# A change to a kernel

A Trainium2 kernel in raw Bass. Each change is traced through the code before it is run; then its result is given, and at the end why.

## The inputs

From the reference program:

~~~python
kernel_name = 'mk_xattn_ffn_d2_seqx_r8_2cc354'
~~~

The reference program's inputs, by name, type and shape:

~~~text
x: float32 [2, 512, 128]
ctx_1024: float32 [2, 77, 128]
L0_xattn_Wq: float32 [128, 128]
L0_xattn_bq: float32 [128]
L0_xattn_Wk: float32 [128, 128]
L0_xattn_bk: float32 [128]
L0_xattn_Wv: float32 [128, 128]
L0_xattn_bv: float32 [128]
L0_xattn_scale: float32 [1, 1, 128]
L0_ffn_Wr: float32 [8, 128]
L0_ffn_W1: float32 [8, 512, 128]
L0_ffn_W2: float32 [8, 128, 256]
L1_xattn_Wq: float32 [128, 128]
L1_xattn_Wkv: float32 [128, 256]
L1_ffn_W1: float32 [512, 128]
L1_ffn_b1: float32 [512]
L1_ffn_W2: float32 [128, 512]
L1_ffn_b2: float32 [128]
~~~

## The kernel

This version passes the check below. Parts that the changes do not touch are left out, as marked.

~~~python
import concourse.bass as bass
from concourse import mybir
from contextlib import ExitStack
import numpy as np
P = 128
B, N_TOK, C = 2, 512, 128
CTX = 77
HEADS = 16
HEAD_DIM = C // HEADS
EXPERTS, FFN = 8, 256
TILES = N_TOK // P
CHUNKS_PER_EXPERT = FFN // P
CHUNKS = EXPERTS * CHUNKS_PER_EXPERT
FF1 = 4 * C
FF1_CHUNKS = FF1 // P
KV_COLS = C + HEADS
W2_LAG = 3
CATCH_UP = 11
TAIL_WARM = [14, 6, 12, 4, 6]
WARM = [4, 0, 9, 2, 8, 2]
RAW = 4
FOCUS_EPS = 1e-6
LN_EPS = 1e-5
PACK = {}
_at = 0
for _name, _width in (("scale_bq", 2), ("ctxT", B * CTX), ("Wkv0", 2 * C), ("ident", C), ("Wq0", C),
                      ("Wkv1", 2 * C), ("Wq1T", C), ("WrT", EXPERTS), ("b1", FF1_CHUNKS), ("b2", 1),
                      ("kv_mask", KV_COLS), ("iota", EXPERTS)):
    PACK[_name] = (_at, _at + _width)
    _at += _width
PACK_COLS = _at
FIRST_COLS = PACK["Wq0"][1]
ROW_COLS = B * 2 * C
def build(nc, x, pack, rows, w1, w2, ternary_w, out):
    f32, f32r, u32 = mybir.dt.float32, mybir.dt.float32r, mybir.dt.uint32
    ALU, ACT, AX = mybir.AluOpType, mybir.ActivationFunctionType, mybir.AxisListType
    ctx = ExitStack()
    with ctx:
        def sb(name, shape, dt=f32):
            return ctx.enter_context(nc.sbuf_tensor(name, shape, dt))
        def sem(name):
            return ctx.enter_context(nc.semaphore(name))
        def bank(name):
            return ctx.enter_context(nc.psum_tensor(name, [P, 512], f32))
        def per_half(name, shape, dt=f32):
            return [sb(f"{name}_{h}", shape, dt) for h in range(B)]
        small = sb("small", [P, PACK_COLS])
        row_sb = sb("row_sb", [1, ROW_COLS])
        w1_raw = sb("w1_raw", [P, RAW, 2 * FFN])
        w2_raw = sb("w2_raw", [P, RAW, CHUNKS_PER_EXPERT, C])
        tw_raw = sb("tw_raw", [P, 2, FF1])
        x_in = per_half("x_in", [P, TILES, C])
        def packed(name):
            a, b = PACK[name]
            return small[:, a:b]
# ... lines 56 to 61 left out
        tern = sb("tern", [P, 2, FF1], f32r)
# ... lines 63 to 93 left out
        LN = range(8)
# ... lines 95 to 138 left out
        yT = q_six
        SG, SW, AB, HL = 3, 3, 3, 4
# ... lines 141 to 146 left out
        gelu = [q_relu[0], q_relu[1], q_sq[0], q_sq[1]]
        gelu_hi, gelu_lo = hid_hi, hid_lo
# ... lines 149 to 153 left out
        side1 = bank("side1")
        y_ps = [spread_ps, side0]
# ... lines 156 to 160 left out
        small_in, rest_in, rows_in, tw_in = sem("small_in"), sem("rest_in"), sem("rows_in"), sem("tw_in")
# ... lines 162 to 186 left out
        xn2_hi_ready, xn2T_ready, xn2_lo_ready = sem("xn2_hi_ready"), sem("xn2T_ready"), sem("xn2_lo_ready")
        logits_ready, logits_read, gap_ready, gap_tanh_ready = (
            sem("logits_ready"), sem("logits_read"), sem("gap_ready"), sem("gap_tanh_ready"))
        route_ready, routeT_ps_ready, routeT_ready = (
            sem("route_ready"), sem("routeT_ps_ready"), sem("routeT_ready"))
        spread_ready, route_b_ready = sem("spread_ready"), sem("route_b_ready")
        gate_ready, val_ready = sem("gate_ready"), sem("val_ready")
        silu_ready, gated_ready, hid_ready = sem("silu_ready"), sem("gated_ready"), sem("hid_ready")
        hid_hi_ready, hid_lo_ready, w2_done = sem("hid_hi_ready"), sem("hid_lo_ready"), sem("w2_done")
        acc_ready, moeT_ready, moe_ps_ready, x2_ready = (
            sem("acc_ready"), sem("moeT_ready"), sem("moe_ps_ready"), sem("x2_ready"))
        xn3T_ready, score_ps_ready, s_shift_ready, s_exp_ready = (
            sem("xn3T_ready"), sem("score_ps_ready"), sem("s_shift_ready"), sem("s_exp_ready"))
        probsT_ps_ready, probsT_ready = sem("probsT_ps_ready"), sem("probsT_ready")
        att1_ps_ready, x3_ready = sem("att1_ps_ready"), sem("x3_ready")
        xn4_hi_ready, xn4_lo_ready = sem("xn4_hi_ready"), sem("xn4_lo_ready")
        ff_ps_ready, gelu_ready, gelu_hi_ready, gelu_lo_ready = (
            sem("ff_ps_ready"), sem("gelu_ready"), sem("gelu_hi_ready"), sem("gelu_lo_ready"))
        y_ps_ready, y_ready, y_stored = sem("y_ps_ready"), sem("y_ready"), sem("y_stored")
        dve_chain, act_chain, pool_chain = sem("dve_chain"), sem("act_chain"), sem("pool_chain")
        def ln_index(layer, h, which):
            return 4 * layer + 2 * h + which
        def rests(n):
            return {2: [], 3: [0], 4: [1], 5: [2, 3]}.get(n, [n - 2] if n > 5 else [])
        block = ctx.enter_context(nc.Block())
        @block.sync
        def _(sp_q):
            sp_q.dma_start(row_sb[:, :], rows).then_inc(rows_in, 16)
            sp_q.dma_start(x_in[0][:, :, :], x[0].rearrange("(p t) c -> p t c", t=TILES)).then_inc(x_loaded[0], 16)
            sp_q.dma_start(small[:, 0:FIRST_COLS], pack[:, 0:FIRST_COLS]).then_inc(small_in, 16)
            sp_q.dma_start(x_in[1][:, :, :], x[1].rearrange("(p t) c -> p t c", t=TILES)).then_inc(x_loaded[1], 16)
            sp_q.dma_start(small[:, FIRST_COLS:], pack[:, FIRST_COLS:]).then_inc(rest_in, 16)
            for e in range(EXPERTS):
                if e >= RAW:
                    sp_q.wait_ge(w_lo_ready, 2 * (e - RAW) + 2)
                sp_q.dma_start(w1_raw[:, e % RAW, :], w1[:, e, :]).then_inc(w1_in[e], 16)
                sp_q.dma_start(w2_raw[:, e % RAW, :, :], w2[:, e, :, :]).then_inc(w2_in[e], 16)
                if e == RAW - 1:
                    sp_q.dma_start(tw_raw[:, :, :], ternary_w).then_inc(tw_in, 16)
            for h in range(B):
                sp_q.wait_ge(y_ready, h + 1)
                sp_q.dma_start(out[:, h, :], yT[h][:, :]).then_inc(y_stored, 16)
            sp_q.wait_ge(y_stored, 16 * B)
        @block.gpsimd
        def _(pool):
            nc.gpsimd.memset(ones[:, :], 1.0).then_inc(ones_set, 1)
            nc.gpsimd.memset(half_power[:, :], 0.5).then_inc(powers_set, 1)
            nc.gpsimd.memset(neg_half_power[:, :], -0.5).then_inc(powers_set, 1)
            nc.gpsimd.memset(v_ones[:, :, C:KV_COLS], 1.0).then_inc(v_ones_set, 1)
            pool.wait_ge(powers_set, 2)
            def rstd(i):
                pool.wait_ge(var_ready[i], 1)
                nc.gpsimd.tensor_tensor(ln_rstd[i][:, :], ln_var[i][:, :], neg_half_power[:, 0:TILES],
                                        ALU.pow).then_inc(rstd_ready[i], 1)
            def k_root():
                pool.wait_ge(k_ratio_ready, 1)
                nc.gpsimd.tensor_tensor(k_factor[:, :], k_ratio[:, :], half_power[0:CTX, 0:B],
                                        ALU.pow).then_inc(k_factor_ready, 1)
            def q_root(h):
                pool.wait_ge(q_ratio_ready, h + 1)
                nc.gpsimd.tensor_tensor(q_inv[h][:, :], q_ratio[h][:, :], half_power[:, 0:TILES],
                                        ALU.pow).then_inc(q_inv_ready, 1)
            def w1_rest(e):
                pool.wait_ge(w_hi_ready, 2 * e + 1)
                nc.gpsimd.tensor_tensor(w1_lo[:, e, :], w1_raw[:, e % RAW, :], w1_hi[:, e, :].bitcast(f32),
                                        ALU.subtract).then_inc(w_lo_ready, 1)
            def w2_rest(e):
                pool.wait_ge(w_hi_ready, 2 * e + 2)
                nc.gpsimd.tensor_tensor(w2_lo[:, e, :, :], w2_raw[:, e % RAW, :, :], w2_hi[:, e, :, :].bitcast(f32),
                                        ALU.subtract).then_inc(w_lo_ready, 1)
            def weigh(n):
                pool.wait_ge(gated_ready, n + 1)
                pool.wait_ge(route_b_ready, n // CHUNKS_PER_EXPERT + 1)
                if n >= AB:
                    pool.wait_ge(hid_lo_ready, n - AB + 1)
                nc.gpsimd.tensor_tensor(hid[n % AB][:, :], gated[n % SW][:, :],
                                        route_b[(n // CHUNKS_PER_EXPERT) % 2][:, :],
                                        ALU.mult).then_inc(hid_ready, 1)
            def ff_round(h, c):
                k = FF1_CHUNKS * h + c
                pool.wait_ge(gelu_ready, k + 1)
                if h:
                    pool.wait_ge(y_ps_ready, h)
                else:
                    pool.wait_ge(w2_done, B * CHUNKS - HL + c + 1)
                nc.gpsimd.tensor_scalar(gelu_hi[c][:, :], gelu[c][:, :], 1.0, 0.0, ALU.mult, ALU.add).then_inc(gelu_hi_ready, 1)
            rstd(ln_index(0, 0, 0))
            w1_rest(0)
            w2_rest(0)
            k_root()
            w1_rest(1)
            w2_rest(1)
            rstd(ln_index(0, 1, 0))
            q_root(0)
# ... lines 281 to 287 left out
            for e in range(5, 8):
                w1_rest(e)
                w2_rest(e)
            for n in range(B * CHUNKS - 1):
                weigh(n)
                if n == 2:
                    q_root(1)
                if n == 7:
                    rstd(ln_index(0, 1, 1))
                if n == 22:
                    rstd(ln_index(1, 0, 0))
            rstd(ln_index(1, 1, 0))
            rstd(ln_index(1, 0, 1))
            ff_round(0, 0)
            ff_round(0, 1)
            rstd(ln_index(1, 1, 1))
            ff_round(0, 2)
            ff_round(0, 3)
            for c in range(FF1_CHUNKS):
                ff_round(1, c)
        @block.scalar
        def _(act):
            def w_hi(e):
                act.wait_ge(w1_in[e], 16)
                nc.scalar.activation(w1_hi[:, e, :], w1_raw[:, e % RAW, :], ACT.Copy).then_inc(w_hi_ready, 1)
                act.wait_ge(w2_in[e], 16)
                nc.scalar.activation(w2_hi[:, e, :, :], w2_raw[:, e % RAW, :, :], ACT.Copy).then_inc(w_hi_ready, 1)
            def softplus():
                act.wait_ge(small_in, 16)
                a, _b = PACK["scale_bq"]
                nc.scalar.activation(sp_abs[:, :], small[:, a:a + 1], ACT.Abs).then_inc(act_chain, 1)
                act.wait_ge(act_chain, 1)
                nc.scalar.activation(sp_exp[:, :], sp_abs[:, :], ACT.Exp, scale=-1.0).then_inc(act_chain, 1)
                act.wait_ge(act_chain, 2)
                nc.scalar.activation(sp_ln[:, :], sp_exp[:, :], ACT.Ln, bias=1.0).then_inc(sp_ln_ready, 1)
            def k_squares(src, dst, ready, row, done):
                act.wait_ge(ready, 1)
                for b in range(B):
                    nc.scalar.activation(dst[:, b, :], src[:, b, :], ACT.Square,
                                         accum_out=k_sums[:, row, b:b + 1]).then_inc(done, 1)
            def ctx1_reads():
                act.wait_ge(k1T_ps_ready, 1)
                nc.scalar.activation(k1T[:, :], val_ps[0][:, 0:B * CTX], ACT.Copy).then_inc(k1T_ready, 1)
                act.wait_ge(v1_ps_ready, 1)
                nc.scalar.activation(v1[:, :, :], val_ps[1][0:CTX, 0:B * C].rearrange("p (b c) -> p b c", b=B),
                                     ACT.Copy).then_inc(v1_ready, 1)
            def wqk_read():
                act.wait_ge(wqk_ps_ready, 1)
                nc.scalar.activation(wq_k1T[:, :], val_ps[0][:, 0:B * CTX], ACT.Copy).then_inc(wqk_ready, 1)
            def abs_sums():
                act.wait_ge(tw_in, 16)
                for i in range(2):
                    if i:
                        act.wait_ge(abs_ready, i)
                    nc.scalar.activation(below[:, :], tw_raw[:, i, :], ACT.Abs,
                                         accum_out=abs_sum[:, i:i + 1]).then_inc(abs_ready, 1)
            def copy_T(dst, src, i, done):
                act.wait_ge(lnT_ps_ready[i], 1)
                nc.scalar.activation(dst[:, :], src[:, :], ACT.Copy).then_inc(done, 1)
            def q_first(h):
                act.wait_ge(q_ps_ready, h + 1)
                act.wait_ge(sp_ready, 1)
                nc.scalar.activation(q_relu[h][:, :], q_ps[h][:, :], ACT.Relu, bias=bq_inv_sp[:, :],
                                     scale=inv_sp[:, :]).then_inc(q_relu_ready, 1)
            def q_square(h):
                act.wait_ge(q_relu_ready, h + 1)
                nc.scalar.activation(q_sq[h][:, :], q_relu[h][:, :], ACT.Square, bias=eps_inv_sp[:, :]).then_inc(q_sq_ready, 1)
            def q_sixth(h):
                act.wait_ge(q_cube_ready, h + 1)
                nc.scalar.activation(q_six[h][:, :], q_cube[h][:, :], ACT.Square).then_inc(q_six_ready, 1)
            def xn2_columns(h):
                if h:
                    act.wait_ge(xn2_lo_ready, h)
                    act.wait_ge(logits_ready, h)
                copy_T(xn2T, side0, ln_index(0, h, 1), xn2T_ready)
                nc.scalar.activation(xn2_hi[h][:, :], side0[:, :], ACT.Copy).then_inc(xn2_hi_ready, 1)
            def keep_att0():
                act.wait_ge(att0_ps_ready, 2)
                act.wait_ge(q_sums_ready, 2)
                for bank_sb, bank_ps, cols in zip(att0_in[1], att0_ps[1], (P + 2 * KV_COLS, 2 * KV_COLS)):
                    nc.scalar.activation(bank_sb[:, 0:cols], bank_ps[:, 0:cols], ACT.Copy).then_inc(att0_kept, 1)
            def route_tanh(h):
                act.wait_ge(gap_ready, h + 1)
                nc.scalar.activation(gap_tanh[h][:, :], gap[h][:, :], ACT.Tanh, scale=0.5).then_inc(gap_tanh_ready, 1)
            def silu(n):
                act.wait_ge(gate_ready, n + 1)
                if n >= SG:
                    act.wait_ge(gated_ready, n - SG + 1)
                nc.scalar.activation(silu_g[n % SG][:, :], gate_ps[n % 2][:, :], ACT.Silu).then_inc(silu_ready, 1)
            def read_spread(g):
                act.wait_ge(spread_ready, g + 1)
                if g >= 2:
                    act.wait_ge(hid_ready, CHUNKS_PER_EXPERT * (g - 1))
                nc.scalar.activation(route_b[g % 2][:, :], spread_ps[:, :], ACT.Copy).then_inc(route_b_ready, 1)
            def hid_round(n):
                act.wait_ge(hid_ready, n + 1)
                if n >= HL:
                    act.wait_ge(w2_done, n - HL + 1)
                nc.scalar.activation(hid_hi[n % HL][:, :], hid[n % AB][:, :], ACT.Copy).then_inc(hid_hi_ready, 1)
            def read_acc(h):
                act.wait_ge(acc_ready, h + 1)
                nc.scalar.activation(moeT[h][:, :], acc_ps[:, :], ACT.Copy).then_inc(moeT_ready, 1)
            def softmax_exp(h):
                act.wait_ge(s_shift_ready, h + 1)
                nc.scalar.activation(s_exp[h][:, :, :], s_shift[h][:, :, :], ACT.Exp,
                                     scale=float(1.0 / np.sqrt(C))).then_inc(s_exp_ready, 1)
            def read_probsT(h):
                act.wait_ge(probsT_ps_ready, h + 1)
                nc.scalar.activation(probsT[h][:, :], side1[0:CTX, :], ACT.Copy).then_inc(probsT_ready, 1)
            def ff_gelu(h, c):
                k = FF1_CHUNKS * h + c
                act.wait_ge(ff_ps_ready, k + 1)
                if h:
                    act.wait_ge(gelu_lo_ready, k - FF1_CHUNKS + 1)
                a, _b = PACK["b1"]
                nc.scalar.activation(gelu[c][:, :], ff_ps[c][:, :], ACT.Gelu,
                                     bias=small[:, a + c:a + c + 1]).then_inc(gelu_ready, 1)
            def finish_last():
                act.wait_ge(y_ps_ready, B)
                a, b = PACK["b2"]
                nc.scalar.activation(yT[B - 1][:, :], y_ps[B - 1][:, :], ACT.Identity,
                                     bias=small[:, a:b]).then_inc(y_ready, 1)
            nc.scalar.preload_act_table_set("natural_log_exp_and_others")
            softplus()
            nc.scalar.preload_act_table_set("silu_and_others")
            w_hi(0)
            copy_T(xn1T[0], side0, ln_index(0, 0, 0), xn1T_ready)
            k_squares(k_div, k_sq, k_div_ready, 0, k_sq_ready)
            q_first(0)
            k_squares(k_cube, k_six, k_cube_ready, 1, k_six_ready)
            q_square(0)
            w_hi(1)
# ... lines 420 to 434 left out
            route_tanh(0)
            for n in range(B * CHUNKS):
                if n == CHUNKS + W2_LAG:
                    read_acc(0)
                silu(n)
# ... lines 440 to 475 left out
        def _(dve):
            links = [0]
            def link(ins):
                links[0] += 1
                ins.then_inc(dve_chain, 1)
                dve.wait_ge(dve_chain, links[0])
            def ln_sums(src, i):
                for t in range(TILES):
                    last = nc.vector.bn_stats(ln_stats[i][:, t, :], src[:, t, :])
                link(last)
            def ln_var_sum(i):
                for t in range(TILES):
                    last = nc.vector.bn_aggr(ln_mv[i][:, t, :], ln_stats[i][:, t, :])
                link(last)
                nc.vector.tensor_scalar(ln_var[i][:, :], ln_mv[i][:, :, 1], LN_EPS, None, ALU.add).then_inc(var_ready[i], 1)
            def ln_begin(src, i):
                ln_sums(src, i)
                ln_var_sum(i)
            def ln_end(src, i):
                dve.wait_ge(rstd_ready[i], 1)
                for t in range(TILES):
                    nc.vector.tensor_scalar(ln_out[i][:, t, :], src[:, t, :], ln_mv[i][:, t, 0:1],
                                            ln_rstd[i][:, t:t + 1], ALU.subtract, ALU.mult).then_inc(ln_ready[i], 1)
            def softplus_end():
                dve.wait_ge(small_in, 16)
                dve.wait_ge(sp_ln_ready, 1)
                a, b = PACK["scale_bq"]
                link(nc.vector.scalar_tensor_tensor(out=sp[:, :], in0=small[:, a:a + 1], scalar=0.0, in1=sp_ln[:, :],
                                                    op0=ALU.max, op1=ALU.add))
                link(nc.vector.reciprocal(inv_sp[:, :], sp[:, :]))
                nc.vector.tensor_scalar(inv_diag[:, :], ident, inv_sp[:, :], None, ALU.mult).then_inc(inv_diag_ready, 1)
                nc.vector.tensor_scalar(eps_inv_sp[:, :], inv_sp[:, :], FOCUS_EPS, None, ALU.mult)
                nc.vector.tensor_tensor(bq_inv_sp[:, :], inv_sp[:, :], small[:, a + 1:b], ALU.mult).then_inc(sp_ready, 1)
            def keys_first():
                dve.wait_ge(kv_ps_ready, 1)
# ... lines 511 to 517 left out
            def keys_cube():
                dve.wait_ge(k_sq_ready, B)
                nc.vector.tensor_tensor(k_cube[:, :, :], k_sq[:, :, :], k_div[:, :, :], ALU.mult).then_inc(k_cube_ready, 1)
            def keys_ratio():
                dve.wait_ge(k_six_ready, B)
                link(nc.vector.reciprocal(k_rec[:, :], k_sums[:, 1, :]))
                nc.vector.tensor_tensor(k_ratio[:, :], k_sums[:, 0, :], k_rec[:, :], ALU.mult).then_inc(k_ratio_ready, 1)
            def keys_end():
                dve.wait_ge(k_factor_ready, 1)
                for b in range(B):
                    last = nc.vector.tensor_scalar(k_feat[:, b, :], k_cube[:, b, :], k_factor[:, b:b + 1], None, ALU.mult)
                last.then_inc(k_feat_ready, 1)
            def kv_mask():
                dve.wait_ge(kvh_ps_ready, 1)
                dve.wait_ge(rest_in, 16)
                nc.vector.tensor_tensor(kv_heads[:, :, :],
                                        acc_ps[:, 0:B * KV_COLS].rearrange("p (b c) -> p b c", b=B),
                                        packed("kv_mask").unsqueeze(1).broadcast_to([P, B, KV_COLS]),
                                        ALU.mult).then_inc(kvh_ready, 1)
            def select_round():
                nc.vector.tensor_tensor(select[:, :, :],
                                        ident[0:2 * EXPERTS, 0:EXPERTS].unsqueeze(2).broadcast_to([2 * EXPERTS, EXPERTS, P]),
                                        ident[0:2 * EXPERTS, EXPERTS:2 * EXPERTS].unsqueeze(2).broadcast_to([2 * EXPERTS, EXPERTS, P]),
                                        ALU.add).then_inc(select_ready, 1)
            def q_third(h):
                dve.wait_ge(q_sq_ready, h + 1)
                nc.vector.scalar_tensor_tensor(out=q_cube[h][:, :], in0=q_relu[h][:, :], scalar=eps_inv_sp[:, :],
                                               in1=q_sq[h][:, :], op0=ALU.add, op1=ALU.mult).then_inc(q_cube_ready, 1)
            def att0_begin(h):
                dve.wait_ge(q_sums_ready, h + 1)
                if h:
                    dve.wait_ge(att0_kept, 2)
                link(nc.vector.reciprocal(q_rec[h][:, :], att0_in[h][0][:, 0:TILES]))
                nc.vector.tensor_tensor(q_ratio[h][:, :], att0_in[h][0][:, TILES:2 * TILES], q_rec[h][:, :],
                                        ALU.mult).then_inc(q_ratio_ready, 1)
# ... lines 553 to 574 left out
            def xn2_rest(h):
                dve.wait_ge(xn2T_ready, h + 1)
                dve.wait_ge(xn2_hi_ready, h + 1)
                nc.vector.tensor_tensor(xn2_lo[h][:, :], xn2T[:, :], xn2_hi[h][:, :].bitcast(f32),
                                        ALU.subtract).then_inc(xn2_lo_ready, 1)
# ... lines 580 to 609 left out
            def route_T(h):
                dve.wait_ge(routeT_ps_ready, h + 1)
                nc.vector.tensor_copy(routeT[h][:, :], side1[0:2 * EXPERTS, :]).then_inc(routeT_ready, 1)
            def hidden(n):
                dve.wait_ge(val_ready, n + 1)
                dve.wait_ge(silu_ready, n + 1)
                if n >= SW:
                    dve.wait_ge(hid_ready, n - SW + 1)
                nc.vector.tensor_tensor(gated[n % SW][:, :], val_ps[n % 2][:, :], silu_g[n % SG][:, :],
                                        ALU.mult).then_inc(gated_ready, 1)
            def weigh_last(n):
                dve.wait_ge(gated_ready, n + 1)
                dve.wait_ge(route_b_ready, n // CHUNKS_PER_EXPERT + 1)
                dve.wait_ge(hid_ready, n)
                dve.wait_ge(hid_lo_ready, n - AB + 1)
                nc.vector.tensor_tensor(hid[n % AB][:, :], gated[n % SW][:, :],
                                        route_b[(n // CHUNKS_PER_EXPERT) % 2][:, :],
                                        ALU.mult).then_inc(hid_ready, 1)
            def hidden_rest(n):
                dve.wait_ge(hid_hi_ready, n + 1)
                if n >= HL:
                    dve.wait_ge(w2_done, n - HL + 1)
                nc.vector.tensor_tensor(hid_lo[n % HL][:, :], hid[n % AB][:, :], hid_hi[n % HL][:, :].bitcast(f32),
                                        ALU.subtract).then_inc(hid_lo_ready, 1)
            def thresholds():
                dve.wait_ge(abs_ps_ready, 1)
                link(nc.vector.tensor_scalar(t_scale[:, :], side0[:, 0:2], 1.0 / (FF1 * C), 1e-8, ALU.mult, ALU.max))
                nc.vector.tensor_scalar(t_hi[:, :], t_scale[:, :], 0.5, None, ALU.mult)
                link(nc.vector.tensor_scalar(t_lo[:, :], t_scale[:, :], -0.5, None, ALU.mult))
            def ternary(i):
                if i:
                    dve.wait_ge(tern_ready, i)
                link(nc.vector.tensor_scalar(below[:, :], tw_raw[:, i, :], t_lo[:, i:i + 1], None, ALU.is_lt))
                nc.vector.scalar_tensor_tensor(out=tern[:, i, :], in0=tw_raw[:, i, :], scalar=t_hi[:, i:i + 1],
                                               in1=below[:, :], op0=ALU.is_gt, op1=ALU.subtract).then_inc(tern_ready, 1)
            def add_moe(h):
                dve.wait_ge(moe_ps_ready, h + 1)
                nc.vector.tensor_tensor(x2[h][:, :, :], layer1_ps[h][:, :].rearrange("p (t c) -> p t c", t=TILES),
                                        x1[h][:, :, :], ALU.add).then_inc(x2_ready, 1)
                dve.wait_ge(x2_ready, h + 1)
            def softmax_shift(h):
                dve.wait_ge(score_ps_ready, h + 1)
                sc = layer1_ps[h][:, 0:TILES * CTX].rearrange("p (t k) -> p t k", t=TILES)
                link(nc.vector.tensor_reduce(s_max[h][:, :], sc, AX.X, ALU.max))
                nc.vector.tensor_tensor(s_shift[h][:, :, :], sc, s_max[h][:, :].unsqueeze(2).broadcast_to([P, TILES, CTX]),
                                        ALU.subtract).then_inc(s_shift_ready, 1)
            def softmax_sum(h):
                dve.wait_ge(s_exp_ready, h + 1)
                link(nc.vector.tensor_reduce(s_sum[h][:, :], s_exp[h][:, :, :], AX.X, ALU.add))
                link(nc.vector.reciprocal(s_inv[h][:, :], s_sum[h][:, :]))
            def add_att1(h):
                dve.wait_ge(att1_ps_ready, h + 1)
                for t in range(TILES):
                    nc.vector.scalar_tensor_tensor(out=x3[h][:, t, :], in0=layer1_ps[h][:, t * P:(t + 1) * P],
                                                   scalar=s_inv[h][:, t:t + 1], in1=x2[h][:, t, :],
                                                   op0=ALU.mult, op1=ALU.add).then_inc(x3_ready, 1)
                dve.wait_ge(x3_ready, TILES * (h + 1))
            def xn4_rest(h):
                dve.wait_ge(xn4_hi_ready, h + 1)
                nc.vector.tensor_tensor(xn4_lo[h][:, :], layer1_ps[h][:, :], xn4_hi[h][:, :].bitcast(f32),
                                        ALU.subtract).then_inc(xn4_lo_ready, 1)
            def ff_rest(h, c):
                k = FF1_CHUNKS * h + c
                dve.wait_ge(gelu_hi_ready, k + 1)
                nc.vector.tensor_tensor(gelu_lo[c][:, :], gelu[c][:, :], gelu_hi[c][:, :].bitcast(f32),
                                        ALU.subtract).then_inc(gelu_lo_ready, 1)
            def finish_first():
                dve.wait_ge(y_ps_ready, 1)
                a, b = PACK["b2"]
                nc.vector.tensor_scalar(yT[0][:, :], y_ps[0][:, :], small[:, a:b], None, ALU.add).then_inc(y_ready, 1)
            dve.wait_ge(x_loaded[0], 16)
            ln_begin(x_in[0], ln_index(0, 0, 0))
            softplus_end()
            ln_end(x_in[0], ln_index(0, 0, 0))
            keys_first()
            keys_cube()
            dve.wait_ge(x_loaded[1], 16)
            ln_begin(x_in[1], ln_index(0, 1, 0))
            keys_ratio()
# ... lines 689 to 701 left out
            route_weights(0)
            for n in range(B * CHUNKS):
                hidden(n)
                if n == 0:
# ... lines 706 to 738 left out
                if n == 23:
                    ln_var_sum(ln_index(1, 0, 0))
                if n == 24:
                    ln_end(x2[0], ln_index(1, 0, 0))
                if n == 29:
                    softmax_shift(0)
            weigh_last(B * CHUNKS - 1)
            hidden_rest(B * CHUNKS - 2)
            hidden_rest(B * CHUNKS - 1)
            add_moe(1)
            ln_begin(x2[1], ln_index(1, 1, 0))
            softmax_sum(0)
            add_att1(0)
            ln_end(x2[1], ln_index(1, 1, 0))
            ln_begin(x3[0], ln_index(1, 0, 1))
            softmax_shift(1)
            ln_end(x3[0], ln_index(1, 0, 1))
            softmax_sum(1)
            xn4_rest(0)
            add_att1(1)
            ln_begin(x3[1], ln_index(1, 1, 1))
            ff_rest(0, 0)
            ff_rest(0, 1)
            ln_end(x3[1], ln_index(1, 1, 1))
            ff_rest(0, 2)
            xn4_rest(1)
            ff_rest(0, 3)
            finish_first()
            for c in range(FF1_CHUNKS):
                ff_rest(1, c)
        @block.tensor
        def _(pe):
            def ln_T(dst, i):
                for t in range(TILES):
                    pe.wait_ge(ln_ready[i], t + 1)
                    last = nc.tensor.transpose(dst[:, t * P:(t + 1) * P], ln_out[i][:, t, :], ident)
                last.then_inc(lnT_ps_ready[i], 1)
            def keep_warm(ps, passes):
                for _ in range(passes):
                    nc.tensor.matmul(ps[:, 0:P], ones[:, :], ones[:, :], start=True, stop=True)
            def bias_rows():
                pe.wait_ge(rows_in, 16)
                nc.tensor.matmul(gate_ps[0][0:CTX, :], ones[0:1, 0:CTX], row_sb[:, :], start=True, stop=False)
            def inverse_row():
                pe.wait_ge(inv_diag_ready, 1)
                nc.tensor.matmul(gate_ps[1][0:CTX, 0:C], ones[:, 0:CTX], inv_diag[:, :],
                                 start=True, stop=True).then_inc(inv_row_ps_ready, 1)
            def ctx0_keys_values():
                a, b = PACK["Wkv0"]
                pe.wait_ge(small_in, 16)
                for i in range(B):
                    last = nc.tensor.matmul(gate_ps[0][0:CTX, i * 2 * C:(i + 1) * 2 * C], ctxT[:, i * CTX:(i + 1) * CTX],
                                            small[:, a:b], start=False, stop=(i == B - 1))
                last.then_inc(kv_ps_ready, 1)
            def ctx1_keys_values():
                a, _b = PACK["Wkv1"]
                pe.wait_ge(rest_in, 16)
                nc.tensor.matmul(val_ps[0][:, 0:B * CTX], small[:, a:a + C], ctxT, start=True, stop=True).then_inc(k1T_ps_ready, 1)
                for i in range(B):
                    last = nc.tensor.matmul(val_ps[1][0:CTX, i * C:(i + 1) * C], ctxT[:, i * CTX:(i + 1) * CTX],
                                            small[:, a + C:a + 2 * C], start=True, stop=True)
                last.then_inc(v1_ps_ready, 1)
            def ctx1_wq_keys():
                pe.wait_ge(k1T_ready, 1)
                nc.tensor.matmul(val_ps[0][:, 0:B * CTX], packed("Wq1T"), k1T[:, :], start=True, stop=True).then_inc(wqk_ps_ready, 1)
            def head_sums():
                pe.wait_ge(k_feat_ready, 1)
# ... lines 806 to 810 left out
                last.then_inc(kvh_ps_ready, 1)
            def q_project(h):
                pe.wait_ge(xn1T_ready, h + 1)
                if h:
                    pe.wait_ge(k_div_ready, 1)
                nc.tensor.matmul(q_ps[h][:, :], packed("Wq0"), xn1T[h][:, :], start=True, stop=True).then_inc(q_ps_ready, 1)
            def sum_squares(h):
                pe.wait_ge(q_sq_ready, h + 1)
                if h:
                    pe.wait_ge(kvh_ready, 1)
                else:
                    pe.wait_ge(xn1T_ready, 1)
                for t in range(TILES):
                    nc.tensor.matmul(att0_ps[h][0][:, t:t + 1], q_sq[h][:, t * P:(t + 1) * P], ones[:, 0:1],
                                     start=True, stop=True)
            def sum_sixths(h):
                pe.wait_ge(q_six_ready, h + 1)
                for t in range(TILES):
                    last = nc.tensor.matmul(att0_ps[h][0][:, TILES + t:TILES + t + 1], q_six[h][:, t * P:(t + 1) * P],
                                            ones[:, 0:1], start=True, stop=True)
                last.then_inc(q_sums_ready, 1)
# ... lines 832 to 864 left out
            def spread(g):
                h, e = divmod(g, EXPERTS)
                pe.wait_ge(routeT_ready, h + 1)
                pe.wait_ge(select_ready, 1)
                if g:
                    pe.wait_ge(route_b_ready, g)
                else:
                    pe.wait_ge(att0_kept, 2)
                nc.tensor.matmul(spread_ps[:, :], select[:, e, :], routeT[h][:, :], start=True, stop=True).then_inc(spread_ready, 1)
            def up(n, h, e):
                c = n % CHUNKS_PER_EXPERT
                gate, val = gate_ps[n % 2][:, :], val_ps[n % 2][:, :]
                for ps, col, done in ((gate, FFN + c * P, gate_ready), (val, c * P, val_ready)):
# ... lines 878 to 882 left out
                    pe.wait_ge(xn2_lo_ready, h + 1)
                    nc.tensor.matmul(ps, hi, xn2_lo[h][:, :], start=False, stop=True).then_inc(done, 1)
            def chunk_up(n):
                h, j = divmod(n, CHUNKS)
# ... lines 887 to 899 left out
            def downs(n):
                if n == CATCH_UP:
                    return [n - W2_LAG - 1, n - W2_LAG]
                lag = W2_LAG + 1 if n < CATCH_UP else W2_LAG
                return [n - lag] if n >= lag else []
            def chunk_down(m):
                h, j = divmod(m, CHUNKS)
                e, c = divmod(j, CHUNKS_PER_EXPERT)
                if m == 0:
                    pe.wait_ge(att0_kept, 2)
                if j == 0 and h:
                    pe.wait_ge(moeT_ready, h)
                pe.wait_ge(hid_lo_ready, m + 1)
                hi, lo = hid_hi[m % HL][:, :], hid_lo[m % HL][:, :]
                nc.tensor.matmul(acc_ps[:, :], w2_lo[:, e, c, :], hi, start=(j == 0), stop=False)
                nc.tensor.matmul(acc_ps[:, :], w2_hi[:, e, c, :], lo, start=False, stop=False)
                nc.tensor.matmul(acc_ps[:, :], w2_hi[:, e, c, :], hi, start=False, stop=(j == CHUNKS - 1)).then_inc(w2_done, 1)
                if j == CHUNKS - 1:
                    pe.wait_ge(w2_done, m + 1)
                    pe.sem_inc(acc_ready, 1)
            def ternary_sum():
                pe.wait_ge(abs_ready, 2)
                pe.wait_ge(xn2T_ready, B)
                nc.tensor.matmul(side0[:, 0:2], ones[:, :], abs_sum[:, :], start=True, stop=True).then_inc(abs_ps_ready, 1)
            def moe_turn(h):
                pe.wait_ge(moeT_ready, h + 1)
                if h == 0:
                    pe.wait_ge(tern_ready, 1)
                for t in range(TILES):
                    last = nc.tensor.transpose(layer1_ps[h][:, t * P:(t + 1) * P], moeT[h][:, t * P:(t + 1) * P], ident)
                last.then_inc(moe_ps_ready, 1)
            def scores(h):
                pe.wait_ge(xn3T_ready, h + 1)
                pe.wait_ge(x2_ready, h + 1)
                pe.wait_ge(wqk_ready, 1)
                for t in range(TILES):
                    last = nc.tensor.matmul(layer1_ps[h][:, t * CTX:(t + 1) * CTX], xn3T[h][:, t * P:(t + 1) * P],
                                            wq_k1T[:, h * CTX:(h + 1) * CTX], start=True, stop=True)
                last.then_inc(score_ps_ready, 1)
            def probs_turn(h):
                pe.wait_ge(s_exp_ready, h + 1)
                for t in range(TILES):
                    last = nc.tensor.transpose(side1[0:CTX, t * P:(t + 1) * P], s_exp[h][:, t, :], ident)
                last.then_inc(probsT_ps_ready, 1)
            def att1_products(h):
                pe.wait_ge(probsT_ready, h + 1)
                for t in range(TILES):
                    last = nc.tensor.matmul(layer1_ps[h][:, t * C:(t + 1) * C], probsT[h][:, t * P:(t + 1) * P], v1[:, h, :],
                                            start=True, stop=True)
                last.then_inc(att1_ps_ready, 1)
            def residual_T(h):
                pe.wait_ge(x3_ready, TILES * (h + 1))
                if h == 0:
                    pe.wait_ge(route_b_ready, B * EXPERTS)
                else:
                    pe.wait_ge(xn4_lo_ready, h)
                for t in range(TILES):
                    nc.tensor.matmul(y_ps[h][:, t * P:(t + 1) * P], x3[h][:, t, :], ident, start=(t == 0), stop=False,
                                     skip_group_check=True)
            def ff_up_hi(h):
                pe.wait_ge(xn4_hi_ready, h + 1)
                pe.wait_ge(tern_ready, 2)
                for c in range(FF1_CHUNKS):
                    if h:
                        pe.wait_ge(gelu_ready, c + 1)
                    elif c == 0:
                        pe.wait_ge(silu_ready, B * CHUNKS)
                    elif c == 2:
                        pe.wait_ge(gated_ready, B * CHUNKS)
                    nc.tensor.matmul(ff_ps[c][:, :], tern[:, 0, c * P:(c + 1) * P], xn4_hi[h][:, :],
                                     start=True, stop=False)
            def ff_up_lo(h):
                pe.wait_ge(xn4_lo_ready, h + 1)
                for c in range(FF1_CHUNKS):
                    nc.tensor.matmul(ff_ps[c][:, :], tern[:, 0, c * P:(c + 1) * P], xn4_lo[h][:, :],
                                     start=False, stop=True).then_inc(ff_ps_ready, 1)
            def ff_down(h, c):
                pe.wait_ge(gelu_lo_ready, FF1_CHUNKS * h + c + 1)
                w = tern[:, 1, c * P:(c + 1) * P]
                nc.tensor.matmul(y_ps[h][:, :], w, gelu_lo[c][:, :], start=False, stop=False, skip_group_check=True)
                last = nc.tensor.matmul(y_ps[h][:, :], w, gelu_hi[c][:, :], start=False, stop=(c == FF1_CHUNKS - 1),
                                        skip_group_check=True)
                if c == FF1_CHUNKS - 1:
                    last.then_inc(y_ps_ready, 1)
            pe.wait_ge(ones_set, 1)
            keep_warm(acc_ps, WARM[0])
            bias_rows()
            keep_warm(acc_ps, WARM[1])
            ctx0_keys_values()
            inverse_row()
            ln_T(side0, ln_index(0, 0, 0))
            ctx1_keys_values()
            q_project(0)
            keep_warm(spread_ps, WARM[2])
            sum_squares(0)
            sum_sixths(0)
            head_sums()
            att0_products(0)
            ln_T(spread_ps, ln_index(0, 1, 0))
            pe.wait_ge(v1_ready, 1)
            keep_warm(val_ps[1], WARM[3])
            q_project(1)
            ctx1_wq_keys()
            keep_warm(val_ps[1], WARM[4])
            sum_squares(1)
            att0_products(1)
            pe.wait_ge(att0_read, 1)
            ln_T(side0, ln_index(0, 0, 1))
            sum_sixths(1)
            keep_warm(val_ps[1], WARM[5])
            router(0)
            for n in range(B * CHUNKS):
                chunk_up(n)
                if n == 1:
# ... lines 1014 to 1035 left out
                if n == 26:
                    pe.wait_ge(routeT_ready, 2)
                    ln_T(side1, ln_index(1, 0, 0))
                if n == 28:
                    scores(0)
            chunk_down(B * CHUNKS - 3)
            chunk_down(B * CHUNKS - 2)
            probs_turn(0)
            chunk_down(B * CHUNKS - 1)
            moe_turn(1)
            att1_products(0)
            pe.wait_ge(silu_ready, B * CHUNKS)
            keep_warm(gate_ps[0], TAIL_WARM[0])
            pe.wait_ge(probsT_ready, 1)
            ln_T(side1, ln_index(1, 1, 0))
            residual_T(0)
            scores(1)
            keep_warm(gate_ps[0], TAIL_WARM[1])
            probs_turn(1)
            ln_T(side0, ln_index(1, 0, 1))
            att1_products(1)
            ff_up_hi(0)
            ff_up_lo(0)
            residual_T(1)
            pe.wait_ge(probsT_ready, 2)
            keep_warm(side1, TAIL_WARM[2])
            ff_down(0, 0)
            ff_down(0, 1)
            ln_T(acc_ps, ln_index(1, 1, 1))
            keep_warm(side1, TAIL_WARM[3])
            ff_up_hi(1)
            ff_down(0, 2)
            ff_up_lo(1)
            ff_down(0, 3)
            keep_warm(side1, TAIL_WARM[4])
            for c in range(FF1_CHUNKS):
                ff_down(1, c)
def kernel(x, ctx_1024, L0_xattn_Wq, L0_xattn_bq, L0_xattn_Wk, L0_xattn_bk, L0_xattn_Wv, L0_xattn_bv,
           L0_xattn_scale, L0_ffn_Wr, L0_ffn_W1, L0_ffn_W2, L1_xattn_Wq, L1_xattn_Wkv, L1_ffn_W1,
           L1_ffn_b1, L1_ffn_W2, L1_ffn_b2):
    import concourse.bacc as bacc
    from concourse.bass_utils import run_bass_kernel_spmd
    f = np.float32
    a = [np.asarray(v) for v in (ctx_1024, L0_xattn_Wq, L0_xattn_bq, L0_xattn_Wk, L0_xattn_bk, L0_xattn_Wv,
                                 L0_xattn_bv, L0_xattn_scale, L0_ffn_Wr, L0_ffn_W1, L0_ffn_W2, L1_xattn_Wq,
                                 L1_xattn_Wkv, L1_ffn_W1, L1_ffn_b1, L1_ffn_W2, L1_ffn_b2)]
    ctx_, wq0, bq, wk0, bk, wv0, bv, scale, wr, w1, w2, wq1, wkv1, tw1, b1, tw2, b2 = a
    head = np.arange(C) // HEAD_DIM
    kv_mask = np.concatenate([head[:, None] == head[None, :], head[:, None] == np.arange(HEADS)[None, :]], 1).astype(f)
    iota = np.tile(np.arange(EXPERTS, dtype=f), (P, 1))
    parts = {
        "ctxT": ctx_.reshape(B * CTX, C).T, "Wkv0": np.concatenate([wk0, wv0], 1), "Wq0": wq0,
        "scale_bq": np.stack([scale.reshape(C), bq], 1), "ident": np.eye(C, dtype=f), "Wkv1": wkv1, "Wq1T": wq1.T,
        "WrT": wr.T, "b1": b1.reshape(FF1_CHUNKS, P).T, "b2": b2.reshape(C, 1), "kv_mask": kv_mask, "iota": iota,
    }
    arrays = {
        "x": np.ascontiguousarray(np.asarray(x)),
        "pack": np.ascontiguousarray(np.concatenate([parts[k] for k in PACK], 1)),
        "rows": np.concatenate([bk, bv, bk, bv]).reshape(1, ROW_COLS),
        "w1": np.ascontiguousarray(w1.transpose(2, 0, 1)),
        "w2": np.ascontiguousarray(w2.reshape(EXPERTS, C, CHUNKS_PER_EXPERT, P).transpose(3, 0, 2, 1)),
        "ternary_w": np.ascontiguousarray(np.stack([tw1.T, tw2.reshape(C, FF1_CHUNKS, P).transpose(2, 1, 0).reshape(P, FF1)], 1)),
    }
    nc = bacc.Bacc("TRN2", target_bir_lowering=False, num_devices=1)
    args = [nc.dram_tensor(n, v.shape, mybir.dt.from_np(v.dtype), kind="ExternalInput").ap() for n, v in arrays.items()]
    out = nc.dram_tensor("out", (P, B, N_TOK), mybir.dt.float32, kind="ExternalOutput").ap()
    build(nc, *args, out)
    r = run_bass_kernel_spmd(nc, [arrays], core_ids=[0])
    got = np.asarray(r.results[0]["out"])
    return np.ascontiguousarray(got.reshape(C, B, TILES, P).transpose(1, 3, 2, 0).reshape(B, N_TOK, C))
~~~

## The check

Each version is built for the chip and then run in the instruction-level simulator with its race detector on. The run must end, and the outputs must be finite and agree with the reference within bounds. A version can fail by a data race, a semaphore race, a deadlock, NaN or inf, wrong values, a read of memory that it has not written, or a refusal by the build. The simulator fills memory that was never written with NaN and refuses most reads of bytes that still belong to an earlier tile.

## Change 1, to the kernel above

~~~diff
--- before.py
+++ after.py
@@ -16,8 +16,8 @@
 KV_COLS = C + HEADS
 W2_LAG = 3
 CATCH_UP = 11
-TAIL_WARM = [14, 6, 12, 4, 6]
-WARM = [4, 0, 9, 2, 8, 2]
+TAIL_WARM = [14, 4, 12, 4]
+WARM = [5, 0, 6, 2, 8, 2]
 RAW = 4
 FOCUS_EPS = 1e-6
 LN_EPS = 1e-5
@@ -193,8 +193,8 @@
         gate_ready, val_ready = sem("gate_ready"), sem("val_ready")
         silu_ready, gated_ready, hid_ready = sem("silu_ready"), sem("gated_ready"), sem("hid_ready")
         hid_hi_ready, hid_lo_ready, w2_done = sem("hid_hi_ready"), sem("hid_lo_ready"), sem("w2_done")
-        acc_ready, moeT_ready, moe_ps_ready, x2_ready = (
-            sem("acc_ready"), sem("moeT_ready"), sem("moe_ps_ready"), sem("x2_ready"))
+        moeT_ready, moe_ps_ready, x2_ready = (
+            sem("moeT_ready"), sem("moe_ps_ready"), sem("x2_ready"))
         xn3T_ready, score_ps_ready, s_shift_ready, s_exp_ready = (
             sem("xn3T_ready"), sem("score_ps_ready"), sem("s_shift_ready"), sem("s_exp_ready"))
         probsT_ps_ready, probsT_ready = sem("probsT_ps_ready"), sem("probsT_ready")
@@ -202,7 +202,7 @@
         xn4_hi_ready, xn4_lo_ready = sem("xn4_hi_ready"), sem("xn4_lo_ready")
         ff_ps_ready, gelu_ready, gelu_hi_ready, gelu_lo_ready = (
             sem("ff_ps_ready"), sem("gelu_ready"), sem("gelu_hi_ready"), sem("gelu_lo_ready"))
-        y_ps_ready, y_ready, y_stored = sem("y_ps_ready"), sem("y_ready"), sem("y_stored")
+        y_ps_ready, y_ready, y_stored = sem("y_ps_ready"), [sem(f"y_ready_{h}") for h in range(B)], sem("y_stored")
         dve_chain, act_chain, pool_chain = sem("dve_chain"), sem("act_chain"), sem("pool_chain")
         def ln_index(layer, h, which):
             return 4 * layer + 2 * h + which
@@ -211,7 +211,6 @@
         block = ctx.enter_context(nc.Block())
         @block.sync
         def _(sp_q):
-            sp_q.dma_start(row_sb[:, :], rows).then_inc(rows_in, 16)
             sp_q.dma_start(x_in[0][:, :, :], x[0].rearrange("(p t) c -> p t c", t=TILES)).then_inc(x_loaded[0], 16)
             sp_q.dma_start(small[:, 0:FIRST_COLS], pack[:, 0:FIRST_COLS]).then_inc(small_in, 16)
             sp_q.dma_start(x_in[1][:, :, :], x[1].rearrange("(p t) c -> p t c", t=TILES)).then_inc(x_loaded[1], 16)
@@ -224,7 +223,7 @@
                 if e == RAW - 1:
                     sp_q.dma_start(tw_raw[:, :, :], ternary_w).then_inc(tw_in, 16)
             for h in range(B):
-                sp_q.wait_ge(y_ready, h + 1)
+                sp_q.wait_ge(y_ready[h], 1)
                 sp_q.dma_start(out[:, h, :], yT[h][:, :]).then_inc(y_stored, 16)
             sp_q.wait_ge(y_stored, 16 * B)
         @block.gpsimd
@@ -262,13 +261,9 @@
                 nc.gpsimd.tensor_tensor(hid[n % AB][:, :], gated[n % SW][:, :],
                                         route_b[(n // CHUNKS_PER_EXPERT) % 2][:, :],
                                         ALU.mult).then_inc(hid_ready, 1)
-            def ff_round(h, c):
-                k = FF1_CHUNKS * h + c
-                pool.wait_ge(gelu_ready, k + 1)
-                if h:
-                    pool.wait_ge(y_ps_ready, h)
-                else:
-                    pool.wait_ge(w2_done, B * CHUNKS - HL + c + 1)
+            def ff_round(c):
+                pool.wait_ge(gelu_ready, c + 1)
+                pool.wait_ge(w2_done, B * CHUNKS - HL + c + 1)
                 nc.gpsimd.tensor_scalar(gelu_hi[c][:, :], gelu[c][:, :], 1.0, 0.0, ALU.mult, ALU.add).then_inc(gelu_hi_ready, 1)
             rstd(ln_index(0, 0, 0))
             w1_rest(0)
@@ -298,13 +293,10 @@
                     rstd(ln_index(1, 0, 0))
             rstd(ln_index(1, 1, 0))
             rstd(ln_index(1, 0, 1))
-            ff_round(0, 0)
-            ff_round(0, 1)
+            ff_round(0)
             rstd(ln_index(1, 1, 1))
-            ff_round(0, 2)
-            ff_round(0, 3)
-            for c in range(FF1_CHUNKS):
-                ff_round(1, c)
+            for c in range(1, FF1_CHUNKS):
+                ff_round(c)
         @block.scalar
         def _(act):
             def w_hi(e):
@@ -385,7 +377,7 @@
                     act.wait_ge(w2_done, n - HL + 1)
                 nc.scalar.activation(hid_hi[n % HL][:, :], hid[n % AB][:, :], ACT.Copy).then_inc(hid_hi_ready, 1)
             def read_acc(h):
-                act.wait_ge(acc_ready, h + 1)
+                act.wait_ge(w2_done, CHUNKS * (h + 1))
                 nc.scalar.activation(moeT[h][:, :], acc_ps[:, :], ACT.Copy).then_inc(moeT_ready, 1)
             def softmax_exp(h):
                 act.wait_ge(s_shift_ready, h + 1)
@@ -406,7 +398,8 @@
                 act.wait_ge(y_ps_ready, B)
                 a, b = PACK["b2"]
                 nc.scalar.activation(yT[B - 1][:, :], y_ps[B - 1][:, :], ACT.Identity,
-                                     bias=small[:, a:b]).then_inc(y_ready, 1)
+                                     bias=small[:, a:b]).then_inc(y_ready[B - 1], 1)
+            act.dma_start(row_sb[:, :], rows).then_inc(rows_in, 16)
             nc.scalar.preload_act_table_set("natural_log_exp_and_others")
             softplus()
             nc.scalar.preload_act_table_set("silu_and_others")
@@ -668,15 +661,14 @@
                 dve.wait_ge(xn4_hi_ready, h + 1)
                 nc.vector.tensor_tensor(xn4_lo[h][:, :], layer1_ps[h][:, :], xn4_hi[h][:, :].bitcast(f32),
                                         ALU.subtract).then_inc(xn4_lo_ready, 1)
-            def ff_rest(h, c):
-                k = FF1_CHUNKS * h + c
-                dve.wait_ge(gelu_hi_ready, k + 1)
+            def ff_rest(c):
+                dve.wait_ge(gelu_hi_ready, c + 1)
                 nc.vector.tensor_tensor(gelu_lo[c][:, :], gelu[c][:, :], gelu_hi[c][:, :].bitcast(f32),
                                         ALU.subtract).then_inc(gelu_lo_ready, 1)
             def finish_first():
                 dve.wait_ge(y_ps_ready, 1)
                 a, b = PACK["b2"]
-                nc.vector.tensor_scalar(yT[0][:, :], y_ps[0][:, :], small[:, a:b], None, ALU.add).then_inc(y_ready, 1)
+                nc.vector.tensor_scalar(yT[0][:, :], y_ps[0][:, :], small[:, a:b], None, ALU.add).then_inc(y_ready[0], 1)
             dve.wait_ge(x_loaded[0], 16)
             ln_begin(x_in[0], ln_index(0, 0, 0))
             softplus_end()
@@ -745,9 +737,9 @@
             weigh_last(B * CHUNKS - 1)
             hidden_rest(B * CHUNKS - 2)
             hidden_rest(B * CHUNKS - 1)
+            softmax_sum(0)
             add_moe(1)
             ln_begin(x2[1], ln_index(1, 1, 0))
-            softmax_sum(0)
             add_att1(0)
             ln_end(x2[1], ln_index(1, 1, 0))
             ln_begin(x3[0], ln_index(1, 0, 1))
@@ -757,15 +749,13 @@
             xn4_rest(0)
             add_att1(1)
             ln_begin(x3[1], ln_index(1, 1, 1))
-            ff_rest(0, 0)
-            ff_rest(0, 1)
+            ff_rest(0)
             ln_end(x3[1], ln_index(1, 1, 1))
-            ff_rest(0, 2)
+            ff_rest(1)
+            ff_rest(2)
             xn4_rest(1)
-            ff_rest(0, 3)
+            ff_rest(3)
             finish_first()
-            for c in range(FF1_CHUNKS):
-                ff_rest(1, c)
         @block.tensor
         def _(pe):
             def ln_T(dst, i):
@@ -914,9 +904,6 @@
                 nc.tensor.matmul(acc_ps[:, :], w2_lo[:, e, c, :], hi, start=(j == 0), stop=False)
                 nc.tensor.matmul(acc_ps[:, :], w2_hi[:, e, c, :], lo, start=False, stop=False)
                 nc.tensor.matmul(acc_ps[:, :], w2_hi[:, e, c, :], hi, start=False, stop=(j == CHUNKS - 1)).then_inc(w2_done, 1)
-                if j == CHUNKS - 1:
-                    pe.wait_ge(w2_done, m + 1)
-                    pe.sem_inc(acc_ready, 1)
             def ternary_sum():
                 pe.wait_ge(abs_ready, 2)
                 pe.wait_ge(xn2T_ready, B)
@@ -973,12 +960,18 @@
                 for c in range(FF1_CHUNKS):
                     nc.tensor.matmul(ff_ps[c][:, :], tern[:, 0, c * P:(c + 1) * P], xn4_lo[h][:, :],
                                      start=False, stop=True).then_inc(ff_ps_ready, 1)
-            def ff_down(h, c):
-                pe.wait_ge(gelu_lo_ready, FF1_CHUNKS * h + c + 1)
+            def ff_down(c):
+                pe.wait_ge(gelu_lo_ready, c + 1)
                 w = tern[:, 1, c * P:(c + 1) * P]
-                nc.tensor.matmul(y_ps[h][:, :], w, gelu_lo[c][:, :], start=False, stop=False, skip_group_check=True)
-                last = nc.tensor.matmul(y_ps[h][:, :], w, gelu_hi[c][:, :], start=False, stop=(c == FF1_CHUNKS - 1),
+                nc.tensor.matmul(y_ps[0][:, :], w, gelu_lo[c][:, :], start=False, stop=False, skip_group_check=True)
+                last = nc.tensor.matmul(y_ps[0][:, :], w, gelu_hi[c][:, :], start=False, stop=(c == FF1_CHUNKS - 1),
                                         skip_group_check=True)
+                if c == FF1_CHUNKS - 1:
+                    last.then_inc(y_ps_ready, 1)
+            def ff_down_last(c):
+                pe.wait_ge(gelu_ready, FF1_CHUNKS + c + 1)
+                last = nc.tensor.matmul(y_ps[1][:, :], tern[:, 1, c * P:(c + 1) * P].bitcast(f32), gelu[c][:, :],
+                                        start=False, stop=(c == FF1_CHUNKS - 1), skip_group_check=True)
                 if c == FF1_CHUNKS - 1:
                     last.then_inc(y_ps_ready, 1)
             pe.wait_ge(ones_set, 1)
@@ -988,8 +981,8 @@
             ctx0_keys_values()
             inverse_row()
             ln_T(side0, ln_index(0, 0, 0))
+            q_project(0)
             ctx1_keys_values()
-            q_project(0)
             keep_warm(spread_ps, WARM[2])
             sum_squares(0)
             sum_sixths(0)
@@ -1048,8 +1041,8 @@
             keep_warm(gate_ps[0], TAIL_WARM[0])
             pe.wait_ge(probsT_ready, 1)
             ln_T(side1, ln_index(1, 1, 0))
+            scores(1)
             residual_T(0)
-            scores(1)
             keep_warm(gate_ps[0], TAIL_WARM[1])
             probs_turn(1)
             ln_T(side0, ln_index(1, 0, 1))
@@ -1059,17 +1052,16 @@
             residual_T(1)
             pe.wait_ge(probsT_ready, 2)
             keep_warm(side1, TAIL_WARM[2])
-            ff_down(0, 0)
-            ff_down(0, 1)
+            ff_down(0)
             ln_T(acc_ps, ln_index(1, 1, 1))
+            ff_down(1)
             keep_warm(side1, TAIL_WARM[3])
             ff_up_hi(1)
-            ff_down(0, 2)
             ff_up_lo(1)
-            ff_down(0, 3)
-            keep_warm(side1, TAIL_WARM[4])
+            ff_down(2)
+            ff_down(3)
             for c in range(FF1_CHUNKS):
-                ff_down(1, c)
+                ff_down_last(c)
 def kernel(x, ctx_1024, L0_xattn_Wq, L0_xattn_bq, L0_xattn_Wk, L0_xattn_bk, L0_xattn_Wv, L0_xattn_bv,
            L0_xattn_scale, L0_ffn_Wr, L0_ffn_W1, L0_ffn_W2, L1_xattn_Wq, L1_xattn_Wkv, L1_ffn_W1,
            L1_ffn_b1, L1_ffn_W2, L1_ffn_b2):
~~~

### Trace

1. Hunks in diff order.
- `TAIL_WARM` has four entries, `WARM` new counts: warm-up matmuls into acc_ps, spread_ps, gate_ps[0], side1.
- `acc_ready` removed; `y_ready` becomes a list of two semaphores.
- SP loses the `row_sb` load; SP waits `y_ready[h]`.
- Pool: `ff_round(c)` runs for the first half only, four calls, with `rstd(ln_index(1, 1, 1))` after the first.
- ACT: `read_acc` waits on `w2_done`; `finish_last` increments `y_ready[B - 1]`; the `row_sb` load moves to ACT.
- DVE: `ff_rest(c)` first half only; `finish_first` increments `y_ready[0]`; `softmax_sum(0)` moves before `add_moe(1)`; the tail is reordered.
- PE: self-wait and `sem_inc` removed; `ff_down(c)` for y_ps[0]; new `ff_down_last(c)` for y_ps[1]; `q_project(0)` before `ctx1_keys_values()`; `scores(1)` before `residual_T(0)`; tail reordered.

2. `TAIL_WARM`: the calls index [0], [1], [2], [3], and the call with [4] is removed. `WARM` keeps six entries. `keep_warm(acc_ps, 5)` precedes `bias_rows`, which uses gate_ps[0]; `keep_warm(spread_ps, 6)` sits where nine passes sat. Only repetition counts move.

3. `row_sb` load. `act.dma_start(row_sb[:, :], rows).then_inc(rows_in, 16)` comes first on ACT. The Trainium skill's DMA page counts ACT as a hardware-generation queue, so a plain load is legal there. The reader is `bias_rows` behind `pe.wait_ge(rows_in, 16)`; one DMA alone feeds that semaphore, so 16 means fully landed.

4. `read_acc`. For h=0 the wait is `w2_done` >= 16, for h=1 it is 32. `w2_done` rises once per chunk, on that chunk's third matmul; the Trainium skill's TensorE page says matmuls complete in program order, so 16 means chunks 0 to 15 are all in acc_ps. Could chunk 16 overwrite first? `chunk_down(16)` has j=0, h=1, and waits `moeT_ready` >= 1, which `read_acc(0)` raises. For h=1, `moe_turn(1)` waits `moeT_ready` 2. The removed PE self-wait protected only the `sem_inc`. No printed line still names `acc_ready`.

5. `y_ready`. With one counter and two incrementing engines, the second half no longer follows `finish_first`, since the Pool wait on `y_ps_ready` is gone. Can a wrong increment satisfy SP? `y_ready[0]` comes from DVE only, `y_ready[1]` from ACT only, each waited at 1. `y_ps_ready` is raised to 1 by `ff_down(3)` and to 2 by `ff_down_last(3)`, both on PE in order. While DVE reads y_ps[0] (spread_ps), PE writes y_ps[1] (side0): separate banks.

6. gelu buffers. First half: `ff_round(c)` waits `gelu_ready` c+1 and `w2_done` 32-4+c+1 = 29+c. The last chunk using hid_hi[c] and hid_lo[c] is m = 28+c, done at 29+c. `ff_rest(c)` follows `gelu_hi_ready` c+1 and raises `gelu_lo_ready`, up to 4. Second half: `ff_gelu(1, c)` waits `ff_ps_ready` 5+c and `gelu_lo_ready` c+1, maximum 4, so it is met. Overwriting gelu[c] then is safe: its Pool reader and DVE reader both precede `gelu_lo_ready` c+1, and PE reads only gelu_hi/gelu_lo for the first half. `ff_down_last(c)` waits `gelu_ready` 5..8, the ACT increments of the second half. Nothing rewrites gelu[c] later.

7. `ff_down_last` operands. `tern[:, 1, ...].bitcast(f32)` is a [128,128] 4-byte view, and gelu[c] supplies 512 fp32 columns, one bank. Is an fp32 matmul used elsewhere? `q_project` multiplies packed f32 weights by xn1T at 512 columns. tern holds -1, 0, 1, the difference of `is_gt` and `is_lt`, exact in either reading, and `ternary(1)` wrote it before `tern_ready` 2, which PE waited on in `ff_up_hi`. Unrounded gelu replaces the hi/lo pair, so accuracy does not fall. The group begins with `residual_T(1)`, start at t=0; the later three transposing matmuls and these four accumulate, where bits are either clear or set as intended. Does a `start=True` hit side0 in between? After `residual_T(1)` the starts go to side1, acc_ps and ff_ps. The definition of ff_ps is unseen, but its waits on `silu_ready` and `gated_ready` point to the gate and val banks.

8. layer1_ps is not printed. `xn4_rest(h)` reads layer1_ps[h] after `ln_T(side0, ln_index(1, 0, 1))` and `ln_T(acc_ps, ln_index(1, 1, 1))`, which indicates layer1_ps = side0, acc_ps. Then `residual_T(1)` on side0 is ordered by `pe.wait_ge(xn4_lo_ready, h)`, unchanged.

9. `scores(1)` before `residual_T(0)`. `scores(1)` waits `xn3T_ready` 2 and `x2_ready` 2, so acc_ps has been read by `add_moe(1)`. `residual_T(0)` needs `x3_ready` 4, from `add_att1(0)`, which DVE issues before the `ln_end` that already gates `ln_T(side1, ln_index(1, 1, 0))`. There is no cycle, and spread_ps is still protected by `route_b_ready` 16.

10. `softmax_sum(0)` earlier on DVE. It waits `s_exp_ready` 1. Could ACT issue `softmax_exp(0)` only after something needing `add_moe(1)`? PE runs `probs_turn(0)`, which waits `s_exp_ready` 1, before `chunk_down(31)`; `read_acc(1)` needs `w2_done` 32. An ACT order with the exp after `read_acc(1)` would have hung the passing version, so the exp is earlier. The `link` calls count in issue order, and `add_att1(0)` reads s_inv[0] behind the second link's wait.

11. `q_project(0)` before `ctx1_keys_values()`. Wq0 ends at FIRST_COLS, loaded under `small_in`, which PE waited on in `ctx0_keys_values`. `xn1T_ready` 1 comes from ACT `copy_T`, after `softplus` and `w_hi(0)`, none needing ctx1. q_ps[0] has no printed definition; the old order wrote it right after val_ps with no wait for the readers, so sharing val_ps would have raced there. The val_ps readers still wait `k1T_ps_ready` and `v1_ps_ready`.

12. Tail cycle test. PE: `ff_down(0)`, `ln_T(acc_ps)`, `ff_down(1)`, `ff_up_hi(1)`, `ff_up_lo(1)`, `ff_down(2)`, `ff_down(3)`. DVE: `ff_rest(0)`, `ln_end`, `ff_rest(1)`, `ff_rest(2)`, `xn4_rest(1)`, `ff_rest(3)`. Pool: `ff_round(0)`, `rstd`, then 1 to 3.
`ln_end` needs Pool's `rstd`, after `gelu_ready` 1 and a `var_ready` raised by the earlier `ln_begin(x3[1])`. `ln_T(acc_ps)` needs only `gelu_lo_ready` 1 and `ln_ready`; before, it needed two gelu chunks. ACT's place for xn4_hi(1) is unseen, but the old PE order put it after gelu chunk 1, and that is compatible here.
`ff_down(1)` needs `ff_rest(1)`, hence `gelu_ready` 2. `xn4_rest(1)` needs `gelu_hi_ready` 3 through the preceding `ff_rest(2)`, as in the old order. `ff_up_hi(1)` wants `gelu_ready` 4, which needs only the first-half `ff_up_lo`. `ff_rest(3)` follows `xn4_rest(1)` and needs gelu 3, no second-half product. ACT's `ff_gelu(1, 0)` needs `ff_ps_ready` 5 and `gelu_lo_ready` 1. The chain drains.

13. Weighing. No fault was found. The riskiest new access is ACT rewriting gelu[c] for the second half, read then directly by PE; `act.wait_ge(gelu_lo_ready, k - FF1_CHUNKS + 1)` and `pe.wait_ge(gelu_ready, FF1_CHUNKS + c + 1)` close it. The remaining doubt is the unseen ACT tail. The forecast is that the version passes.

Verdict before the run: it passes the check (chance of passing: 89 in 100).

### Result

The version passed the check.

## Why change 1 passed

A near version failed with a semaphore race:

~~~text
SemaphoreRace: Activation (I-643) increments semaphore 234:y_ready from 1 to 2 and is not ordered after SP (I-78)'s wait for it >= 1, which can be met by DVE (I-1191) (incremented it to 1) and also by this update: on hardware the wait may pass after either.
~~~

From that version to this one:

~~~diff
--- before.py
+++ after.py
@@ -203,5 +203,5 @@
         ff_ps_ready, gelu_ready, gelu_hi_ready, gelu_lo_ready = (
             sem("ff_ps_ready"), sem("gelu_ready"), sem("gelu_hi_ready"), sem("gelu_lo_ready"))
-        y_ps_ready, y_ready, y_stored = sem("y_ps_ready"), sem("y_ready"), sem("y_stored")
+        y_ps_ready, y_ready, y_stored = sem("y_ps_ready"), [sem(f"y_ready_{h}") for h in range(B)], sem("y_stored")
         dve_chain, act_chain, pool_chain = sem("dve_chain"), sem("act_chain"), sem("pool_chain")
         def ln_index(layer, h, which):
@@ -224,5 +224,5 @@
                     sp_q.dma_start(tw_raw[:, :, :], ternary_w).then_inc(tw_in, 16)
             for h in range(B):
-                sp_q.wait_ge(y_ready, h + 1)
+                sp_q.wait_ge(y_ready[h], 1)
                 sp_q.dma_start(out[:, h, :], yT[h][:, :]).then_inc(y_stored, 16)
             sp_q.wait_ge(y_stored, 16 * B)
@@ -399,5 +399,5 @@
                 a, b = PACK["b2"]
                 nc.scalar.activation(yT[B - 1][:, :], y_ps[B - 1][:, :], ACT.Identity,
-                                     bias=small[:, a:b]).then_inc(y_ready, 1)
+                                     bias=small[:, a:b]).then_inc(y_ready[B - 1], 1)
             act.dma_start(row_sb[:, :], rows).then_inc(rows_in, 16)
             nc.scalar.preload_act_table_set("natural_log_exp_and_others")
@@ -669,5 +669,5 @@
                 dve.wait_ge(y_ps_ready, 1)
                 a, b = PACK["b2"]
-                nc.vector.tensor_scalar(yT[0][:, :], y_ps[0][:, :], small[:, a:b], None, ALU.add).then_inc(y_ready, 1)
+                nc.vector.tensor_scalar(yT[0][:, :], y_ps[0][:, :], small[:, a:b], None, ALU.add).then_inc(y_ready[0], 1)
             dve.wait_ge(x_loaded[0], 16)
             ln_begin(x_in[0], ln_index(0, 0, 0))
~~~

The change drops the waits that ordered the two halves' final steps. Before it, `ff_round(1, c)` waited `y_ps_ready` 1, and the second half's products waited on `ff_rest(1, c)`, which DVE issued after `finish_first()`. So ACT's `finish_last` could not run before DVE's increment, and one counter `y_ready` sufficed. Now `ff_down_last(c)` waits only `gelu_ready`, and `finish_last` waits `y_ps_ready` 2, which PE raises whether or not DVE has run `finish_first`.

The near version kept one `y_ready`. The message names the pair: Activation (I-643) raises it from 1 to 2 and is not ordered after SP (I-78)'s wait for >= 1, which DVE (I-1191) or that update can meet. Were ACT first, SP could store yT[0] before DVE wrote it. The rule is that an increment that the wait did not count, but that can meet it in place of one it counted, must be ordered after the wait or after the increments that it counted; here neither holds, and the early store follows from the code.

This version keeps them apart: `sp_q.wait_ge(y_ready[h], 1)`, with `.then_inc(y_ready[0], 1)` only on DVE and `.then_inc(y_ready[B - 1], 1)` only on ACT. Each wait has a single source. Whether the near version stores wrong data on a chip was not run.

The trace in hindsight. The forecast was right. Step 5 decided it: it saw that "the second half no longer follows `finish_first`" and that each new semaphore has one incrementing engine.

Step 5 gives a wrong reason, though its conclusion holds: the Pool wait on `y_ps_ready` followed PE's `ff_down(0, 3)`, not `finish_first`. What put the second half after `finish_first` was DVE's issue order, since `ff_down(1, c)` waited `gelu_lo_ready` from `ff_rest(1, c)`, issued after `finish_first()`; the change removes that as well.

Step 8 inferred layer1_ps, step 7 ff_ps and step 11 q_ps from unprinted definitions. Steps 10 and 12 rested on ACT's left-out tail. The pass settles those doubts for the simulator.

To carry over. When a change removes waits between two final stages on different engines that increment one counter, check whether a lower wait on it can be met by the wrong engine; a semaphore per producer closes that.
